# A change to a kernel

A Trainium2 kernel in raw Bass. Each change is traced through the code before it is run; then its result is given, and at the end why.

## The kernel

This version passes the check below. Parts that the changes do not touch are left out, as marked.

~~~python
import numpy as np
import concourse.bass as bass
from concourse import mybir
from contextlib import ExitStack
F32, I32, F16, BF16 = mybir.dt.float32, mybir.dt.int32, mybir.dt.float16, mybir.dt.bfloat16
ALU, ACT = mybir.AluOpType, mybir.ActivationFunctionType
def gnn_kernel(nc, x, src, dst, edge_attr, W, b, w1, b1, w2, b2, wg, bg, wu, bu, out):
    P = 128
    N, D = x.shape
    E = src.shape[0]
    DE = edge_attr.shape[1]
    K = P - 2
    GT = 4
    T_REAL = -(-E // K)
    T = -(-T_REAL // (2 * GT)) * 2 * GT
    G = T // GT
    STEPS = G // 2
    R = 5
    RSTEPS = G // R
    assert RSTEPS * R == G
    SLOTS = T * P
    LAST_ROWS = E - (T_REAL - 1) * K
    NODE_GROUP = GT * P
    NG = -(-N // NODE_GROUP)
    NG_LAST_P = (N - (NG - 1) * NODE_GROUP) // GT
    PAIRS = NG // 2
# ... lines 27 to 36 left out
    key_rows = dram("key_rows", (T, P), F32)
# ... lines 38 to 40 left out
    x1_tab = dram("x1_tab", (SLOTS + N, D), F32)
    def slots_of(tab, g):
        return tab[bass.ds(g * (GT * P), GT * P), :].rearrange("(t s) d -> s t d", s=P)
# ... lines 44 to 46 left out
    with ctx:
        def sb(name, shape, dt=F32):
            return ctx.enter_context(nc.sbuf_tensor(name, shape, dt))
        def sem(name):
            return ctx.enter_context(nc.semaphore(name))
        bank = [ctx.enter_context(nc.psum_tensor(f"bank{i}", [P, 512], F32)) for i in range(8)]
        ident = sb("ident", [P, P])
        before = sb("before", [P, P])
        ones = sb("ones", [P, 512])
        onesb = sb("onesb", [P, P], BF16)
        zerosb = sb("zerosb", [P, 512], BF16)
        iota_i = sb("iota_i", [P, HI], I32)
        iota_h = sb("iota_h", [P, HI], F16)
        node_i = sb("node_i", [P, HI], I32)
        edge_i = sb("edge_i", [P, 2, K], I32)
# ... lines 62 to 68 stand in the diff
        bias_rest = sb("bias_rest", [P, 4, D])
        bias_part = sb("bias_part", [P, 4, D], BF16)
        bias3 = sb("bias3", [P, 4, D], BF16)
        plain_h = sb("plain_h", [P, D])
        B_B, B_B2, B_BG, B_BU = range(4)
# ... lines 74 to 76 left out
        QK, QS, QD, QB, QF, QL = range(6)
# ... lines 78 to 87 left out
        cols = sb("cols", [P, 4, T])
# ... lines 89 to 92 left out
        rdst, weight0, weight1 = sb("rdst", [P, T]), sb("weight0", [P, T]), sb("weight1", [P, T])
# ... lines 94 to 104 left out
        s_consts, s_mask0, s_load, s_idx_ld, s_chain = (sem(n) for n in ("s_consts", "s_mask0", "s_load", "s_idx_ld", "s_chain"))
        s_prefill, s_pe0, s_act0 = (sem(n) for n in ("s_prefill", "s_pe0", "s_act0"))
        s_wt = sem("s_wt")
        s_keys, s_tab = sem("s_keys"), sem("s_tab")
        s_hot, s_hot_used = sem("s_hot"), sem("s_hot_used")
        s_pool_turn = sem("s_pool_turn")
        s_act_turn = sem("s_act_turn")
# ... lines 112 to 130 left out
        PT = 2 * GT
# ... lines 132 to 141 left out
        norm_n, norm_e = Norm("norm_n", 2 * PT), Norm("norm_e", R * GT)
        sN = {n: sem("n_" + n) for n in ("z1", "st1", "norm", "x1", "T", "Tev", "O", "h", "z2", "out", "out_v")}
        sN_x, sN_x1st, sN_outst = ([sem(f"n_{n}_{q}") for q in range(2)] for n in ("x", "x1st", "outst"))
        sH_xs, sH_st = ([sem(f"h_{n}{u}") for u in range(4)] for n in ("xs", "st"))
        s_hids = sem("h_ids")
        sA = {n: sem("a_" + n) for n in ("ids", "w", "flw", "part", "partev")}
        sA_xs, sA_tab = ([sem(f"a_{n}{u}") for u in range(4)] for n in ("xs", "tab"))
        s_carry0, s_carry1, s_cst0, s_cst1, s_cpe0, s_cpe1 = (sem(n) for n in ("s_carry0", "s_carry1", "s_cst0", "s_cst1", "s_cpe0", "s_cpe1"))
        AT = (0, 1, 0, 1, 2)
        bx1, bz, bh = view(1, R, "groups"), view(1, R, "groups"), view(1, R, "groups")
        baT = view(1, 3, "rows")
        bS, bxs = view(1, R, "groups"), view(1, R, "groups")
        bkey, bxd = view(1, R, "rows"), view(1, R, "groups")
        sB = {n: sem("b_" + n) for n in ("ids", "S", "A", "Aev", "O", "h", "z", "x1")}
# ... lines 156 to 162 stand in the diff
        cfl = sb("cfl", [P, 2, GT, 2])
        sC = {n: sem("c_" + n) for n in ("ids", "cfl", "T", "sT", "dT", "eT", "H", "h", "G", "g", "M", "m", "part", "partev")}
        sC_xs, sC_xd, sC_ea, sC_st = ([sem(f"c_{n}{u}") for u in range(2)] for n in ("xs", "xd", "ea", "st"))
        dms, dkey, dS, dxd, daT, dh, dz, dout = bxs, bkey, bS, bxd, baT, bh, bz, bx1
        dxT = turned[:, 0:3, :]
        sD = {n: sem("d_" + n) for n in ("ids", "S", "A", "Aev", "T", "Tev", "O", "h", "z", "out")}
        sD_ms, sD_key, sD_xd, sD_st = ([sem(f"d_{n}{u}") for u in range(R)] for n in ("ms", "key", "xd", "st"))
        block = ctx.enter_context(nc.Block())
        def steps(eng, body, count=STEPS):
            body(0)
            with eng.Fori(1, count - 1) as s:
                body(s)
            body(count - 1)
# ... lines 176 to 194 left out
        def first(s):
            return isinstance(s, int) and s == 0
        def before_pair(k, n):
            return isinstance(k, int) and k < n
        def free(eng, semaphore, g, back):
            if not (isinstance(g, int) and g < back):
                eng.wait_ge(semaphore, g - back + 1)
        def back3(u):
            return next(d for d in range(1, R + 1) if AT[(u - d) % R] == AT[u])
        class Chain:
            def __init__(self, eng, semaphore, share=0):
                self.eng, self.semaphore, self.share, self.base, self.used = eng, semaphore, share, 0, 0
            def begin(self, s):
                self.base, self.used = s * self.share, 0
            def link(self, ins, beside=None, n=0):
                self.used += 1
                ins.then_inc(self.semaphore, 1)
                if beside is not None:
                    beside(n)
                self.eng.wait_ge(self.semaphore, self.base + self.used)
            def end(self):
                assert self.used <= self.share, self.used
                if self.used < self.share:
                    self.eng.sem_inc(self.semaphore, self.share - self.used)
        def inv_sqrt(chain, y, v_, mhalf, tmp, beside=None, n=0):
            nc.vector.tensor_scalar(mhalf, v_, -0.5, None, ALU.mult)
            chain.link(nc.vector.tensor_scalar(y.bitcast(I32), v_.bitcast(I32), -0.5, float(0x5F3759DF), ALU.mult, ALU.add), beside, n)
            for i in range(3):
                chain.link(nc.vector.tensor_tensor(tmp, y, y, ALU.mult), beside, n + 3 * i + 1)
                chain.link(nc.vector.tensor_tensor(tmp, tmp, mhalf, ALU.mult), beside, n + 3 * i + 2)
                chain.link(nc.vector.scalar_tensor_tensor(y, tmp, 1.5, y, ALU.add, ALU.mult), beside, n + 3 * i + 3)
        @block.vector
        def _(v):
            prep = Chain(v, s_chain)
            link = prep.link
            nc.vector.memset(dst_i[:, :, :], int(NO_KEY))
            nc.vector.memset(src_i[:, :, :], 0)
            nc.vector.memset(next_i[:, :], int(NO_KEY))
# ... lines 233 to 243 stand in the diff
            nc.vector.tensor_copy(rows[:, QS, :, 0:K], src_i[:, :, :])
            nc.vector.tensor_copy(prev_f[:, :], prev_i[:, :])
            nc.vector.tensor_copy(next_f[:, :], next_i[:, :])
            link(nc.vector.tensor_copy(key[:, :, 0:K], dst_i[:, :, :]))
            nc.vector.tensor_copy(key[:, :, K:K + 1], key[:, :, 0:1])
            link(nc.vector.tensor_copy(key[:, :, K + 1:P], key[:, :, K - 1:K]))
            mark["keys"] = prep.used
# ... lines 251 to 253 left out
            nc.vector.tensor_tensor(rows[:, QB, :, 0:1], key[:, :, 0:1], prev_f[:, :].unsqueeze(2), ALU.not_equal)
# ... lines 255 to 297 left out
            nc.vector.tensor_scalar(hi_i[:, :], ckey, 0.5 - P / 2, 1.0 / P, ALU.add, ALU.mult)
            nc.vector.reciprocal(weight1[:, :], cols[:, QD, :])
            nc.vector.tensor_scalar(tmp_c[:, :], cols[:, QD, :], 1.0, None, ALU.max)
            link(nc.vector.tensor_scalar(valid[:, :], ckey, NO_KEY, None, ALU.is_lt))
            mark["deg"] = prep.used
            nc.vector.tensor_tensor(idx_dst[:, :], ckey, valid[:, :], ALU.mult)
            nc.vector.tensor_tensor(cols[:, QB, :], cols[:, QB, :], valid[:, :], ALU.mult)
            nc.vector.tensor_copy(hi_f[:, :], hi_i[:, :])
            link(nc.vector.scalar_tensor_tensor(weight1[:, :], weight1[:, :], 0.5, valid[:, :], ALU.mult, ALU.mult))
            link(nc.vector.scalar_tensor_tensor(lo_f[:, :], hi_f[:, :], -float(P), ckey, ALU.mult, ALU.add))
            link(nc.vector.scalar_tensor_tensor(cols[:, QB, :], ckey, -SKIP, cols[:, QB, :], ALU.add, ALU.mult))
            nc.vector.tensor_scalar(idx_out[:, :], cols[:, QB, :], SKIP, None, ALU.add)
# ... lines 310 to 316 stand in the diff
            for n in (1, 2):
                link(nc.vector.tensor_copy(bias_part[:, :, :], bias_rest[:, :, :]))
                for w in range(4):
                    nc.vector.scalar_tensor_tensor(bias3[:, w, :], bias_part[:, w, :], third_m[:, n:n + 1], bias3[:, w, :], ALU.mult, ALU.add)
# ... lines 321 to 323 left out
            mark["weights"] = prep.used
            v.wait_ge(s_act0, 1)
            def sums(nm, lo, hi, beside=lambda i: None):
                tmp, st = nm.tmp, nm.st
                nc.vector.tensor_tensor(tmp[:, 0, lo:hi], st[:, lo:hi, 1], st[:, lo:hi, 4], ALU.add)
                nc.vector.tensor_tensor(tmp[:, 1, lo:hi], st[:, lo:hi, 1], st[:, lo:hi, 4], ALU.subtract)
                chain.link(nc.vector.tensor_tensor(tmp[:, 2, lo:hi], st[:, lo:hi, 2], st[:, lo:hi, 5], ALU.add), beside, 0)
                nc.vector.tensor_scalar(nm.mean[:, lo:hi], tmp[:, 0, lo:hi], 0.5, None, ALU.mult)
                chain.link(nc.vector.scalar_tensor_tensor(tmp[:, 3, lo:hi], tmp[:, 1, lo:hi], D / 4.0, tmp[:, 1, lo:hi], ALU.mult, ALU.mult), beside, 1)
                chain.link(nc.vector.tensor_tensor(tmp[:, 3, lo:hi], tmp[:, 3, lo:hi], tmp[:, 2, lo:hi], ALU.add), beside, 2)
                chain.link(nc.vector.tensor_scalar(nm.var[:, lo:hi], tmp[:, 3, lo:hi], 1.0 / D, EPS, ALU.mult, ALU.add), beside, 3)
                inv_sqrt(chain, nm.rstd[:, lo:hi], nm.var[:, lo:hi], nm.mhalf[:, lo:hi], tmp[:, 0, lo:hi], beside, 4)
            def stats(nm, at, z, n):
                for t in range(n):
                    ins = nc.vector.bn_stats(nm.st[:, at + t, :], z[:, t, :])
                return ins
            def normalize(nm, at, dest, z, n):
                for t in range(n):
                    ins = nc.vector.tensor_scalar(dest[:, t, :], z[:, t, :], nm.mean[:, at + t:at + t + 1],
                                                  nm.rstd[:, at + t:at + t + 1], ALU.subtract, ALU.mult)
                return ins
            def first_sum(j, q):
                k = j * 2 + q
                v.wait_ge(sN_x[q], 32 * (j + 1))
                if not before_pair(k, 2):
                    v.wait_ge(sN["x1"], 2 * (k - 1))
                nc.vector.tensor_tensor(nz[q], nx[q], plain_h[:, :].unsqueeze(1).to_broadcast([P, PT, D]),
                                        ALU.add).then_inc(sN["z1"], 1)
            def first_stat(k, q, t):
                if t == 0:
                    v.wait_ge(sN["z1"], k + 1)
                ins = nc.vector.bn_stats(norm_n.st[:, t, :], nz[q][:, t, :])
                if t == PT - 1:
                    ins.then_inc(sN["st1"], 1)
            def nodes(j, q, here=True, ahead=True, beside=lambda i: None, shared=False):
                k = j * 2 + q
                there = not before_pair(k, 2)
                if there:
                    v.wait_ge(sN["h"], 2 * (k - 1))
                    if not before_pair(k, 4):
                        v.wait_ge(sN["out"], k - 3)
                    if shared and not before_pair(k, STEPS + 2):
                        v.wait_ge(sN["out_v"], k - 1 - STEPS)
                    nc.vector.tensor_tensor(nz2[q], nx1[q], nh[q], ALU.add).then_inc(sN["z2"], 1)
                    v.wait_ge(sN["z2"], k - 1)
                    chain.link(stats(norm_n, PT, nz2[q], PT))
                if here:
                    v.wait_ge(sN["st1"], k + 1)
                lo, hi = 0 if here else PT, 2 * PT if there else PT
                if not before_pair(k, 2):
                    v.wait_ge(sN["x1"], 2 * (k - 1))
                if not before_pair(k, 4):
                    v.wait_ge(sN["out"], k - 3)
                if shared and not before_pair(k, STEPS + 1):
                    v.wait_ge(sN["out_v"], k - STEPS)
# ... lines 379 to 387 left out
                nc.vector.scalar_tensor_tensor(shift_n[q][:, lo:hi], norm_n.mean[:, lo:hi], -1.0, norm_n.rstd[:, lo:hi],
                                               ALU.mult, ALU.mult).then_inc(sN["norm"], 1)
                if shared:
                    v.wait_ge(sN_outst[q], 32 * (j - 1))
                    normalize(norm_n, PT + GT, nout[q][:, GT:PT, :], nz2[q][:, GT:PT, :], GT).then_inc(sN["out_v"], 1)
            def hot(s, u, t):
# ... lines 394 to 396 left out
                at = g * GT + t
# ... lines 398 to 401 left out
            chain = Chain(v, sem("s_chain_h"), share=16)
# ... lines 403 to 439 left out
            chain = Chain(v, sem("s_chain_a"), share=18)
            def edge_weights(s, turn_, q):
                for u in range(2):
# ... lines 443 to 447 left out
                    nc.vector.tensor_tensor(weight0[0:K, bass.ds(g * GT, GT)], tabs[0:K, slot, :, 0],
                                            rdst[0:K, bass.ds(g * GT, GT)], ALU.mult).then_inc(sA["w"], 1)
                for u in range(2):
                    g = s * 2 + u
                    v.wait_ge(sA["w"], g + 1)
                    nc.vector.tensor_tensor(flw[:, 2 * q + u, :, :], firstlast[:, bass.ds(g * GT, GT), :],
                                            weight0[:, bass.ds(g * GT, GT)].unsqueeze(2).to_broadcast([P, GT, 2]),
                                            ALU.mult).then_inc(sA["flw"], 1)
            def step_a(s, j, q):
                chain.begin(s)
                end = isinstance(s, int)
                nodes(j, q, not (end and s == STEPS - 1), not (end and s >= STEPS - 2), shared=True)
                if not (end and s < 2):
                    edge_weights(s - 2, turns_a(j, q) - 1, q)
                chain.end()
            steps_a(v, step_a)
            chain.begin(STEPS)
# ... lines 465 to 470 stand in the diff
                nc.vector.tensor_tensor(chain_a[:, 0, 1:T], lk, wh[:, 0:T - 1], ALU.mult)
                nc.vector.tensor_tensor(chain_b[:, 0, 1:T], lk, part[:, 1, 0:T - 1], ALU.mult)
                nc.vector.tensor_tensor(chain_a[:, 1, 0:T - 1], lk, wh[:, 1:T], ALU.mult)
                link(nc.vector.tensor_tensor(chain_b[:, 1, 0:T - 1], lk, part[:, 0, 1:T], ALU.mult))
                nc.vector.tensor_tensor_scan(carry[:, 0, 1:T], chain_a[:, 0, 1:T], chain_b[:, 0, 1:T], 0.0, ALU.mult, ALU.add)
                link(nc.vector.tensor_tensor_scan(carry[:, 1, 0:T - 1][:, ::-1], chain_a[:, 1, 0:T - 1][:, ::-1],
                                                  chain_b[:, 1, 0:T - 1][:, ::-1], 0.0, ALU.mult, ALU.add))
# ... lines 478 to 528 stand in the diff
                if n is not None:
                    v.wait_ge(sC_st[u], 16 * n)
                nc.vector.scalar_tensor_tensor(cm[:, u, :, :].rearrange("p t d -> p (t d)"), cg[:, u, :, :].rearrange("p t d -> p (t d)"),
                                               1.0, bank[5][:, :], ALU.add, ALU.mult).then_inc(sC["m"], 1)
            def step_c(s):
                for u in range(2):
                    g = s * 2 + u
                    if not first(s):
                        v.wait_ge(sC["part"], g - 1)
                    nc.vector.tensor_tensor(cfl[:, u, :, :], firstlast[:, bass.ds(g * GT, GT), :],
                                            weight1[:, bass.ds(g * GT, GT)].unsqueeze(2).to_broadcast([P, GT, 2]),
                                            ALU.mult).then_inc(sC["cfl"], 1)
                    v.wait_ge(sC["T"], g + 1)
                    if not first(s):
                        v.wait_ge(sC["G"], g - 1)
                    nc.vector.tensor_copy(cdT[:, u, :], bank[1][:, :]).then_inc(sC["dT"], 1)
                    if not (first(s) and u == 0):
                        n = s if u == 1 else s - 1
                        early = first(s) or (isinstance(s, int) and s == 1 and u == 0)
                        product_c(g - 1, 1 - u, None if early else n)
            step_c(0)
            step_c(1)
# ... lines 551 to 564 stand in the diff
                turn()
                nc.scalar.activation(part[:, :, bass.ds(g * GT, GT)].rearrange("p a t -> p t a"),
                                     bank[b0 + u][:, 0:2 * GT].rearrange("p (t a) -> p t a", a=2), ACT.Copy).then_inc(s_partev, 1)
            def nodes(j, q, here=True, shared=False):
                k = j * 2 + q
                act.wait_ge(sN["norm"], k + 1)
                if here:
# ... lines 572 to 574 left out
                    for t in range(PT):
                        ins = nc.scalar.activation(nx1[q][:, t, :], nz[q][:, t, :], ACT.Identity, bias=shift_n[q][:, t:t + 1],
                                                   scale=rstd_n[q][:, t:t + 1])
                        if t % GT == GT - 1:
                            ins.then_inc(sN["x1"], 1)
                def keep_turned(w):
                    act.wait_ge(sN["T"], 2 * k + w + 1)
                    if not before_pair(k, 2):
                        act.wait_ge(sN["O"], 2 * k + w - 3)
                    nc.scalar.activation(nx1T[q][:, w, :], bank[w][:, :], ACT.Copy).then_inc(sN["Tev"], 1)
# ... lines 585 to 592 left out
                if there:
# ... lines 594 to 597 left out
                    if shared:
                        ins.then_inc(sN["out"], 1)
                if here:
                    keep_turned(1)
                if there and not shared:
                    second_norm(GT, PT).then_inc(sN["out"], 1)
                if here:
                    if there:
                        act.wait_ge(sN["z2"], k - 1)
                    for w in range(2):
                        act.wait_ge(sN["O"], 2 * k + w + 1)
                        nc.scalar.activation(nh[q][:, w * GT:(w + 1) * GT, :].rearrange("p t d -> p (t d)"), bank[2 + w][:, :],
                                             ACT.Silu).then_inc(sN["h"], 1)
# ... lines 611 to 620 left out
            def tanh_b(g, u):
                act.wait_ge(sB["O"], g + 1)
                free(act, sB["z"], g, R)
                nc.scalar.activation(bh[:, u, :, :].rearrange("p t d -> p (t d)"), bank[3 + AT[u]][:, :], ACT.Tanh).then_inc(sB["h"], 1)
            def step_b(s):
                for u in range(R):
                    g = s * R + u
                    act.wait_ge(sB["A"], g + 1)
                    free(act, sB["O"], g, back3(u))
                    nc.scalar.activation(baT[:, AT[u], :], bank[AT[u]][:, :], ACT.Copy).then_inc(sB["Aev"], 1)
# ... lines 631 to 637 left out
            def gates_c(g, u):
                early = isinstance(g, int) and g < 2
                act.wait_ge(sC["H"], g + 1)
# ... lines 641 to 643 left out
                act.wait_ge(sC["G"], g + 1)
                if not early:
                    act.wait_ge(sC["m"], g - 1)
                nc.scalar.activation(cg[:, u, :, :].rearrange("p t d -> p (t d)"), bank[4][:, :], ACT.Tanh, scale=0.5).then_inc(sC["g"], 1)
            def step_c(s):
                for u in range(2):
                    g = s * 2 + u
                    act.wait_ge(sC["T"], g + 1)
# ... lines 652 to 658 stand in the diff
                        keep_part(g - 2, u, sC["part"], sC["partev"], 6)
            step_c(0)
            step_c(1)
            with act.Fori(2, STEPS) as s:
                step_c(s)
            gates_c(G - 1, 1)
            for u in range(2):
                keep_part(G - 2 + u, u, sC["part"], sC["partev"], 6)
            def silu_d(g, u):
                act.wait_ge(sD["O"], g + 1)
                free(act, sD["z"], g, R)
                nc.scalar.activation(dh[:, u, :, :].rearrange("p t d -> p (t d)"), bank[6 + u % 2][:, :], ACT.Silu).then_inc(sD["h"], 1)
            def step_d(s):
                for u in range(R):
                    g = s * R + u
                    free(act, sD["O"], g, back3(u))
                    act.wait_ge(sD["T"], g + 1)
                    nc.scalar.activation(dxT[:, AT[u], :], bank[3 + AT[u]][:, :], ACT.Copy).then_inc(sD["Tev"], 1)
                    act.wait_ge(sD["A"], g + 1)
                    nc.scalar.activation(daT[:, AT[u], :], bank[AT[u]][:, :], ACT.Copy).then_inc(sD["Aev"], 1)
                    if not (first(s) and u == 0):
# ... lines 680 to 682 left out
            with act.Fori(2, RSTEPS) as s:
                step_d(s)
            silu_d(G - 1, R - 1)
        @block.tensor
        def _(pe):
            mm = nc.tensor.matmul
# ... lines 689 to 695 stand in the diff
                for n, col in enumerate((scan_lo[:, c, K - 1:K], scan_hi[:, c, 0:1], tile_flags[:, c, 0:1], tile_flags[:, c, 1:2])):
                    at = (n % 2) * 2 * P + c * P
                    ins = transpose(bank[n // 2][0:1, at:at + P], col)
            ins.then_inc(s_pe0, 1)
            pe.wait_ge(s_chain, mark["lines"])
# ... lines 701 to 703 left out
            mm(bank[3][:, :], ones[0:1, 0:P], line[0:1, 2:4, :].rearrange("o a b -> o (a b)"), start=True, stop=True).then_inc(s_pe0, 1)
# ... lines 705 to 710 left out
            pe.wait_ge(s_chain, mark["weights"])
            def bias_mm(dest, n):
                return mm(dest, onesb[:, :], bias3[:, n, :].unsqueeze(1).to_broadcast([P, GT, D]), start=True, stop=False)
            def tile_at(t):
                return slice(t * P, (t + 1) * P)
            def nodes(j, q):
                k = j * 2 + q
                for w in range(2):
                    pe.wait_ge(sN["x1"], 2 * k + w + 1)
                    if not before_pair(k, 1):
                        pe.wait_ge(sN["Tev"], 2 * k + w - 1)
                    for t in range(GT):
                        ins = transpose(bank[w][:, tile_at(t)], nx1[q][:, w * GT + t, :])
                    ins.then_inc(sN["T"], 1)
                for w in range(2):
                    pe.wait_ge(sN["Tev"], 2 * k + w + 1)
                    if not before_pair(k, 1):
                        pe.wait_ge(sN["h"], 2 * k + w - 1)
# ... lines 729 to 731 left out
                    ins.then_inc(sN["O"], 1)
# ... lines 733 to 740 left out
            mm(bank[7][:, 0:HI], zerosb[:, 0:P], zerosb[:, 0:HI], start=False, stop=True).then_inc(s_pe0, 1)
            pe.wait_ge(s_chain, mark["counts"])
            mm(bank[5][:, 0:HI], before[:, :], tab[:, 0, :], start=True, stop=True)
            mm(bank[6][:, 0:HI], ones[:, 0:P], tab[:, 0, :], start=True, stop=True).then_inc(s_pe0, 1)
# ... lines 745 to 778 left out
            def out_b(g, u):
                pe.wait_ge(sB["Aev"], g + 1)
# ... lines 781 to 785 left out
                ins.then_inc(sB["O"], 1)
            def step_b(s):
                for u in range(R):
                    g = s * R + u
                    pe.wait_ge(sB_xs[u], 16 * (s + 1))
                    pe.wait_ge(sB["S"], g + 1)
# ... lines 792 to 794 left out
                    ins.then_inc(sB["A"], 1)
# ... lines 796 to 802 left out
            pe.wait_ge(sB["h"], G)
            pe.wait_ge(s_carry0, 1)
            def transposes_c(s, u):
# ... lines 806 to 813 left out
                for t in range(GT):
                    transpose(bank[0][:, tile_at(t)], cxs[:, u, t, :])
                for t in range(GT):
                    transpose(bank[1][:, tile_at(t)], cxd[:, u, t, :])
                for t in range(GT):
                    ins = transpose(bank[2][0:DE, tile_at(t)], cea[:, u, t, :])
                ins.then_inc(sC["T"], 1)
            def messages_c(g, u):
                for n in ("sT", "dT", "eT"):
                    pe.wait_ge(sC[n], g + 1)
                later = not (isinstance(g, int) and g == 0)
                if later:
# ... lines 826 to 837 stand in the diff
                if later:
                    pe.wait_ge(sC["m"], g)
                pe.wait_ge(sC["h"], g + 1)
                bias_mm(bank[5][:, :], B_B2)
                for t in range(GT):
                    ins = mm(bank[5][:, tile_at(t)], chT[:, u, tile_at(t)], w2sb[:, :], start=False, stop=t == GT - 1)
                ins.then_inc(sC["M"], 1)
            def part_c(g, u):
                pe.wait_ge(sC["m"], g + 1)
                pe.wait_ge(sC["cfl"], g + 1)
                if not (isinstance(g, int) and g < 2):
# ... lines 849 to 868 left out
            pe.wait_ge(sC["partev"], G)
            carry_mm(s_cpe1)
            def out_d(g, u):
                pe.wait_ge(sD["Tev"], g + 1)
                pe.wait_ge(sD["Aev"], g + 1)
# ... lines 874 to 879 left out
                ins.then_inc(sD["O"], 1)
            def step_d(s):
                for u in range(R):
                    g = s * R + u
                    pe.wait_ge(sD_xd[u], 16 * (s + 1))
# ... lines 885 to 887 left out
                    ins.then_inc(sD["T"], 1)
                    pe.wait_ge(sD_ms[u], 16 * (s + 1))
                    pe.wait_ge(sD["S"], g + 1)
# ... lines 891 to 893 left out
                    ins.then_inc(sD["A"], 1)
# ... lines 895 to 900 left out
            out_d(G - 1, R - 1)
        @block.sync
        def _(sp):
            sp.wait_ge(s_prefill, 1)
# ... lines 905 to 908 left out
                sp.dma_start(tile[C1_TILES - 1:C1_TILES, 1, 0:LAST_ROWS],
                             lst[(T_REAL - 1) * K:E].rearrange("(t i) -> t i", t=1)).then_inc(s_idx_ld, 16)
            with nc.allow_non_contiguous_dma(reason="one key per tile"):
                pairs = ((prev_i[1:P, 0:1], K - 1, P - 1), (prev_i[0:C1_TILES, 1:2], P * K - 1, C1_TILES),
# ... lines 913 to 920 stand in the diff
            for n, ap in ((B_B, b), (B_B2, b2), (B_BG, bg), (B_BU, bu)):
                sp.dma_start(bias_in[:, n, :], ap.unsqueeze(0).to_broadcast([P, D])).then_inc(s_load, 16)
            sp.wait_ge(s_chain, mark["keys"])
            sp.dma_start(key_rows[0:P, :], rows[:, QK, 0, :]).then_inc(s_keys, 16)
            sp.dma_start(key_rows[P:T, :], rows[0:T - P, QK, 1, :]).then_inc(s_keys, 16)
            def load_nodes(j, q):
                for w in range(2):
                    g = (j * 2 + q) * 2 + w
                    parts = NG_LAST_P if isinstance(g, int) and g == NG - 1 else P
                    sp.dma_start(nx[q][0:parts, w * GT:(w + 1) * GT, :].rearrange("p j d -> p (j d)"),
                                 nodes_of(x, g, 0, parts)).then_inc(sN_x[q], 16)
            def store_nodes(j, q, tile, table, base, s_done, groups=(0, 1)):
                for w in groups:
                    g = (j * 2 + q) * 2 + w
                    parts = NG_LAST_P if isinstance(g, int) and g == NG - 1 else P
                    sp.dma_start(nodes_of(table, g, base, parts),
                                 tile[0:parts, w * GT:(w + 1) * GT, :].rearrange("p j d -> p (j d)")).then_inc(s_done, 16)
            def nodes(j, q, here=True, ahead=True, shared=False):
                k = j * 2 + q
                if ahead:
                    sp.wait_ge(sN["z1"], k + 1)
                    load_nodes(j + 1, q)
                if here:
                    sp.wait_ge(sN["x1"], 2 * (k + 1))
                    store_nodes(j, q, nx1[q], x1_tab, SLOTS, sN_x1st[q])
                if not before_pair(k, 2):
                    sp.wait_ge(sN["out"], k - 1)
                    store_nodes(j - 1, q, nout[q], out, 0, sN_outst[q], (0,))
                    if shared:
                        sp.wait_ge(sN["out_v"], k + 1 - STEPS)
# ... lines 951 to 953 left out
            def step_h(s, j, q):
                for u in range(2):
                    slot = 2 * q + u
                    sp.wait_ge(sH_xs[slot], 64 * (j + 1))
                    sp.dma_start(slots_of(src_feat, s * 2 + u), xs[:, slot, :, :]).then_inc(sH_st[slot], 16)
# ... lines 959 to 969 left out
            def load_a(s, u, slot):
                free(sp, sA["part"], s * 2 + u, 4)
                sp.dma_start(axs[:, slot, :, :], slots_of(src_feat, s * 2 + u)).then_inc(sA_xs[slot], 16)
            def step_a(s, j, q):
                end = isinstance(s, int)
# ... lines 975 to 977 left out
                nodes(j, q, not (end and s == STEPS - 1), not (end and s >= STEPS - 3), True)
# ... lines 979 to 982 left out
            with sp.Fori(1, HALF - 2) as i:
                body(i * 2 + 1, i + HALF + 1, 0)
                body(i * 2 + 2, i + HALF + 1, 1)
            for s in range(STEPS - 4, STEPS):
                body(s, (s + STEPS) // 2, (s + STEPS) % 2)
            nodes(STEPS, 0, False, False, True)
            for u in range(2):
                load_a(STEPS - 1, u, 2 + u)
            sp.wait_ge(s_carry0, 1)
            for side in range(2):
                for c, n in ((0, P), (1, T - P)):
                    sp.dma_start(src_feat.rearrange("(t s) d -> t s d", s=P)[c * P:c * P + n, K + side, :],
                                 carry_rows[0:n, side, c, :]).then_inc(s_cst0, 16)
            sp.wait_ge(s_cst0, 64)
            sp.wait_ge(s_keys, 32)
            def load_b(s, u):
                g = s * R + u
                free(sp, sB["S"], g, R)
                sp.dma_start(bkey[:, u, :], key_rows[bass.ds(g * GT, GT), :].rearrange("t s -> (t s)").unsqueeze(0)
                             .to_broadcast([P, GT * P])).then_inc(sB_key[u], 16)
                free(sp, sB["A"], g, R)
                sp.dma_start(bxs[:, u, :, :], slots_of(src_feat, g)).then_inc(sB_xs[u], 16)
            def store_b(s, u):
                g = s * R + u
                sp.wait_ge(sB["x1"], g + 1)
                sp.dma_start(slots_of(x1_tab, g), bx1[:, u, :, :]).then_inc(sB_st[u], 16)
            def step_b(s):
                if not (isinstance(s, int) and s == RSTEPS - 1):
                    for u in range(R):
                        load_b(s + 1, u)
                if not first(s):
# ... lines 1014 to 1020 left out
            for u in range(R):
                sp.wait_ge(sB_st[u], 16 * RSTEPS)
            def load_c(s, u):
# ... lines 1024 to 1026 left out
                sp.dma_start(cxd[:, u, :, :], slots_of(x1_tab, g)).then_inc(sC_xd[u], 16)
                at = g * (GT * K)
                if isinstance(g, int) and g == G - 1:
                    full = T_REAL - 1 - g * GT
                    sp.dma_start(cea[0:K, u, 0:full, :],
                                 edge_attr[at:at + full * K, :].rearrange("(t i) d -> i t d", i=K)).then_inc(sC_ea[u], 16)
                    sp.dma_start(cea[0:LAST_ROWS, u, full, :], edge_attr[at + full * K:E, :]).then_inc(sC_ea[u], 16)
                else:
                    sp.dma_start(cea[0:K, u, :, :],
                                 edge_attr[bass.ds(at, GT * K), :].rearrange("(t i) d -> i t d", i=K)).then_inc(sC_ea[u], 16)
            def store_c(g, u):
                sp.wait_ge(sC["m"], g + 1)
                sp.dma_start(slots_of(messages, g), cm[:, u, :, :]).then_inc(sC_st[u], 16)
            def step_c(s):
                for u in range(2):
                    if not (isinstance(s, int) and s == STEPS - 1):
                        load_c(s + 1, u)
                    if not (first(s) and u == 0):
# ... lines 1045 to 1051 stand in the diff
            step_c(STEPS - 1)
            store_c(G - 1, 1)
            for u in range(2):
                sp.wait_ge(sC_st[u], 16 * STEPS)
            sp.wait_ge(s_carry1, 1)
            for side in range(2):
                for c, n in ((0, P), (1, T - P)):
                    sp.dma_start(messages.rearrange("(t s) d -> t s d", s=P)[c * P:c * P + n, K + side, :],
                                 carry_rows[0:n, side, c, :]).then_inc(s_cst1, 16)
# ... lines 1061 to 1078 stand in the diff
                for u in range(R):
                    load_residual_d(s + 1, u)
            step_d(0)
            with sp.Fori(1, RSTEPS - 1) as s:
                step_d(s)
            for u in range(R):
                sp.wait_ge(sD_st[u], 64 * RSTEPS)
        @block.gpsimd
        def _(pool):
# ... lines 1088 to 1100 left out
            def take_ids(ids, idx, s, u, s_ids, n=2, slot=None):
                g = s * n + u
                nc.gpsimd.tensor_copy(ids[:, u if slot is None else slot, :], idx[:, bass.ds(g * GT, GT)]).then_inc(s_ids, 1)
                pool.wait_ge(s_ids, g + 1)
                turn()
            def gather(dest, table, ids, u, t, s_done):
                nc.gpsimd.indirect_dma_start(dest, None, table, bass.IndirectOffsetOnAxis(ap=ids[:, u, t:t + 1], axis=0)
                                             ).then_inc(s_done, 16)
# ... lines 1109 to 1133 left out
            def step_b(s):
                for u in range(R):
                    if not first(s):
                        pool.wait_ge(sB["z"], s * R + u - R + 1)
# ... lines 1138 to 1142 left out
            for u in range(R):
                pool.wait_ge(sB_st[u], 16 * RSTEPS)
# ... lines 1145 to 1157 left out
            def step_d(s):
                for u in range(R):
                    if not first(s):
                        pool.wait_ge(sD_st[u], 64 * s)
                        turn()
                    take_ids(ids_d, idx_out, s, u, sD["ids"], R)
                    pool.wait_ge(sD["out"], s * R + u + 1)
                    turn()
                    for t in range(GT):
                        nc.gpsimd.indirect_dma_start(out[:, :], bass.IndirectOffsetOnAxis(ap=ids_d[:, u, t:t + 1], axis=0),
                                                     dout[:, u, t, :], None, bounds_check=N - 1, oob_is_err=False
                                                     ).then_inc(sD_st[u], 16)
# ... lines 1170 to 1186 left out
~~~

## The check

Each version is built for the chip and then run in the instruction-level simulator with its race detector on. The run must end, and the outputs must be finite and agree with the reference within bounds. A version can fail by a data race, a semaphore race, a deadlock, NaN or inf, wrong values, a read of memory that it has not written, or a refusal by the build. The simulator fills memory that was never written with NaN and refuses most reads of bytes that still belong to an earlier tile.

## Change 1, to the kernel above

~~~diff
--- before.py
+++ after.py
@@ -62,7 +62,7 @@
         third_m = sb("third_m", [P, 3])
         Wsb, WT = sb("Wsb", [P, D]), sb("WT", [P, D])
         w1s, w1d, w1e = sb("w1s", [P, D]), sb("w1d", [P, D]), sb("w1e", [DE, D])
-        wgs, wgd, wge = sb("wgs", [P, D]), sb("wgd", [P, D]), sb("wge", [DE, D])
+        wgs, wgd, wge = sb("wgs", [P, D]), sb("wgd", [P, D]), sb("wge", [P, D])
         w2sb, wux, wua = sb("w2sb", [P, D]), sb("wux", [P, D]), sb("wua", [P, D])
         b1c = sb("b1c", [P, 1])
         bias_in = sb("bias_in", [P, 4, D])
@@ -156,7 +156,7 @@
         sB_xs, sB_key, sB_xd, sB_st = ([sem(f"b_{n}{u}") for u in range(R)] for n in ("xs", "key", "xd", "st"))
         cxs, cxd, cea = sb("cxs", [P, 2, GT, D]), sb("cxd", [P, 2, GT, D]), sb("cea", [P, 2, GT, DE])
         turned = sb("turned", [P, 4, GT * P])
-        csT, cdT, ceT = turned[:, 0:2, :], turned[:, 2:4, :], sb("ceT", [DE, 2, GT * P])
+        csT, cdT, ceT = turned[:, 0:2, :], turned[:, 2:4, :], sb("ceT", [P, 2, GT * P])
         per = 2 * GT * P
         chT = tab_flat[:, 0:per].rearrange("p (u e) -> p u e", u=2)
         cg, cm = (tab_flat[:, n * per:(n + 1) * per].rearrange("p (u t d) -> p u t d", u=2, t=GT) for n in (1, 2))
@@ -233,11 +233,14 @@
             link(nc.vector.memset(prev_i[:, :], int(NO_KEY)))
             nc.vector.memset(prev_i[0:1, 0:1], -1).then_inc(s_prefill, 1)
             nc.vector.memset(cea[:, :, :, :], 0.0)
+            nc.vector.memset(ceT[:, :, :], 0.0)
+            nc.vector.memset(wge[:, :], 0.0).then_inc(s_prefill, 1)
             nc.vector.memset(onesb[:, :], 1.0)
             nc.vector.memset(zerosb[:, :], 0.0)
             nc.vector.memset(weight0[:, :], 1.0)
             nc.vector.memset(carry[:, :, :], 0.0)
             link(nc.vector.memset(rows[:, :, :, :], 0.0))
+            link(nc.vector.memset(ceT[DE:DE + 1, :, :], 1.0))
             mark["fills"] = prep.used
             v.wait_ge(s_idx_ld, 16 * 10)
             key = rows[:, QK, :, :]
@@ -310,7 +313,7 @@
             inv_sqrt(prep, rdst[:, :], tmp_c[:, :], half_c[:, :], scr_c[:, :])
             link(nc.vector.tensor_tensor(rdst[:, :], rdst[:, :], valid[:, :], ALU.mult))
             mark["idx"] = prep.used
-            v.wait_ge(s_load, 16 * 15)
+            v.wait_ge(s_load, 16 * 16)
             link(nc.vector.tensor_copy(bias_part[:, :, :], bias_in[:, :, :]))
             nc.vector.tensor_scalar(bias3[:, :, :], bias_part[:, :, :], third_m[:, 0:1], None, ALU.mult)
             link(nc.vector.tensor_tensor(bias_rest[:, :, :], bias_in[:, :, :], bias_part[:, :, :], ALU.subtract))
@@ -465,6 +468,58 @@
             nodes(STEPS, 0, False, False, shared=True)
             edge_weights(STEPS - 2, HALF - 1, 0)
             edge_weights(STEPS - 1, HALF, 1)
+            def select(S, keys, weights, s, u, s_key, s_used, s_out):
+                g = s * R + u
+                v.wait_ge(s_key[u], 16 * (s + 1))
+                free(v, s_used, g, R)
+                for t in range(GT):
+                    at = g * GT + t
+                    ins = nc.vector.tensor_scalar(S[:, u, t, :], keys[:, u, t * P:(t + 1) * P], cols[:, QK, bass.ds(at, 1)],
+                                                  weights[:, bass.ds(at, 1)], ALU.is_equal, ALU.mult)
+                ins.then_inc(s_out, 1)
+            def edge_layer(begin, keys, S, weights, xd, h, z, dest, sem_of, s_key, s_xd, xd_count, s_st, st_count, s_done):
+                def residual(s, u):
+                    g = s * R + u
+                    v.wait_ge(s_xd[u], xd_count * (s + 1))
+                    v.wait_ge(sem_of["h"], g + 1)
+                    free(v, s_done, g, R)
+                    nc.vector.tensor_tensor(z[:, u, :, :], xd[:, u, :, :], h[:, u, :, :], ALU.add).then_inc(sem_of["z"], 1)
+                def statistics(s, u):
+                    v.wait_ge(sem_of["z"], s * R + u + 1)
+                    return stats(norm_e, u * GT, z[:, u, :, :], GT)
+                def norms(s, u, count):
+                    for w in range(u, u + count):
+                        if not (isinstance(s, int) and s == 0):
+                            v.wait_ge(s_st[w], st_count * s)
+                        normalize(norm_e, w * GT, dest[:, w, :, :], z[:, w, :, :], GT).then_inc(s_done, 1)
+                def step(s):
+                    chain.begin(s)
+                    behind = not first(s)
+                    for u in range(R):
+                        select(S, keys, weights, s, u, s_key, sem_of["A"], sem_of["S"])
+                        if behind:
+                            if u:
+                                statistics(s - 1, u - 1)
+                            residual(s - 1, u)
+                    if behind:
+                        chain.link(statistics(s - 1, R - 1))
+                        sums(norm_e, 0, R * GT)
+                        norms(s - 1, 0, R)
+                    chain.end()
+                if begin:
+                    step(0)
+                    return
+                step(1)
+                with v.Fori(2, RSTEPS) as s:
+                    step(s)
+                chain.begin(RSTEPS)
+                v.wait_ge(s_done, G - R)
+                for u in range(R):
+                    residual(RSTEPS - 1, u)
+                for u in range(R):
+                    chain.link(statistics(RSTEPS - 1, u))
+                    sums(norm_e, u * GT, (u + 1) * GT)
+                    norms(RSTEPS - 1, u, 1)
             def carries(s_partev, s_cpe, s_carry):
                 v.wait_ge(s_partev, G)
                 lk, wh = linked[:, 1:T], whole
@@ -478,51 +533,12 @@
                 v.sem_inc(s_cpe, 1)
                 v.wait_ge(s_cpe, 2)
                 nc.vector.tensor_copy(carry_rows[:, :, :, :].rearrange("p a c d -> p (a c d)"), bank[6][:, :]).then_inc(s_carry, 1)
+            layer_b = (bkey, bS, weight0, bxd, bh, bz, bx1, sB, sB_key, sB_xd, 64, sB_st, 16, sB["x1"])
+            chain = Chain(v, sem("s_chain_b"), share=16)
+            v.wait_ge(sN["out"], PAIRS)
+            edge_layer(True, *layer_b)
             carries(sA["partev"], s_cpe0, s_carry0)
-            def select(S, keys, weights, s, u, s_key, s_used, s_out):
-                g = s * R + u
-                v.wait_ge(s_key[u], 16 * (s + 1))
-                free(v, s_used, g, R)
-                for t in range(GT):
-                    at = g * GT + t
-                    ins = nc.vector.tensor_scalar(S[:, u, t, :], keys[:, u, t * P:(t + 1) * P], cols[:, QK, bass.ds(at, 1)],
-                                                  weights[:, bass.ds(at, 1)], ALU.is_equal, ALU.mult)
-                ins.then_inc(s_out, 1)
-            def edge_layer(keys, S, weights, xd, h, z, dest, sem_of, s_key, s_xd, xd_count, s_st, st_count, s_done):
-                def residual(s, u):
-                    g = s * R + u
-                    v.wait_ge(s_xd[u], xd_count * (s + 1))
-                    v.wait_ge(sem_of["h"], g + 1)
-                    free(v, s_done, g, R)
-                    nc.vector.tensor_tensor(z[:, u, :, :], xd[:, u, :, :], h[:, u, :, :], ALU.add).then_inc(sem_of["z"], 1)
-                def statistics(s, u):
-                    v.wait_ge(sem_of["z"], s * R + u + 1)
-                    return stats(norm_e, u * GT, z[:, u, :, :], GT)
-                def step(s, ahead=True):
-                    chain.begin(s)
-                    behind = not first(s)
-                    for u in range(R):
-                        if ahead:
-                            select(S, keys, weights, s, u, s_key, sem_of["A"], sem_of["S"])
-                        if behind:
-                            if u:
-                                statistics(s - 1, u - 1)
-                            residual(s - 1, u)
-                    if behind:
-                        chain.link(statistics(s - 1, R - 1))
-                        sums(norm_e, 0, R * GT)
-                        for u in range(R):
-                            if not (isinstance(s, int) and s == 1):
-                                v.wait_ge(s_st[u], st_count * (s - 1))
-                            normalize(norm_e, u * GT, dest[:, u, :, :], z[:, u, :, :], GT).then_inc(s_done, 1)
-                    chain.end()
-                step(0)
-                step(1)
-                with v.Fori(2, RSTEPS) as s:
-                    step(s)
-                step(RSTEPS, False)
-            chain = Chain(v, sem("s_chain_b"), share=16)
-            edge_layer(bkey, bS, weight0, bxd, bh, bz, bx1, sB, sB_key, sB_xd, 64, sB_st, 16, sB["x1"])
+            edge_layer(False, *layer_b)
             def product_c(g, u, n):
                 v.wait_ge(sC["M"], g + 1)
                 v.wait_ge(sC["g"], g + 1)
@@ -551,14 +567,16 @@
             with v.Fori(2, STEPS) as s:
                 step_c(s)
             product_c(G - 1, 1, STEPS - 1)
+            layer_d = (dkey, dS, weight1, dxd, dh, dz, dout, sD, sD_key, sD_xd, 16, sD_st, 64, sD["out"])
+            chain = Chain(v, sem("s_chain_d"), share=16)
+            edge_layer(True, *layer_d)
             carries(sC["partev"], s_cpe1, s_carry1)
-            chain = Chain(v, sem("s_chain_d"), share=16)
-            edge_layer(dkey, dS, weight1, dxd, dh, dz, dout, sD, sD_key, sD_xd, 16, sD_st, 64, sD["out"])
+            edge_layer(False, *layer_d)
         @block.scalar
         def _(act):
             def turn():
                 act.sem_inc(s_act_turn, 1)
-            act.wait_ge(s_load, 16 * 15)
+            act.wait_ge(s_load, 16 * 16)
             nc.scalar.activation(plain_h[:, :], bias_in[:, B_B, :], ACT.Tanh).then_inc(s_act0, 1)
             def keep_part(g, u, s_part, s_partev, b0):
                 act.wait_ge(s_part, g + 1)
@@ -652,7 +670,7 @@
                     if not first(s):
                         act.wait_ge(sC["G"], g - 1)
                     nc.scalar.activation(csT[:, u, :], bank[0][:, :], ACT.Copy).then_inc(sC["sT"], 1)
-                    nc.scalar.activation(ceT[:, u, :], bank[2][0:DE, :], ACT.Copy).then_inc(sC["eT"], 1)
+                    nc.scalar.activation(ceT[0:DE, u, :], bank[2][0:DE, :], ACT.Copy).then_inc(sC["eT"], 1)
                     if not (first(s) and u == 0):
                         gates_c(g - 1, 1 - u)
                     if not first(s):
@@ -689,7 +707,7 @@
             def transpose(dest, src_, parts=P):
                 return nc.tensor.transpose(dest, src_, ident[0:parts, 0:parts])
             pe.wait_ge(s_consts, 1)
-            pe.wait_ge(s_load, 16 * 15)
+            pe.wait_ge(s_load, 16 * 16)
             transpose(bank[6][:, 0:P], Wsb[:, :]).then_inc(s_wt, 1)
             pe.wait_ge(s_chain, mark["scans"])
             for c in range(2):
@@ -826,12 +844,11 @@
                     pe.wait_ge(sC["h"], g)
                 mm(bank[3][:, :], w1s[:, :], csT[:, u, :], start=True, stop=False)
                 mm(bank[3][:, :], w1d[:, :], cdT[:, u, :], start=False, stop=False)
-                mm(bank[3][:, :], w1e[:, :], ceT[:, u, :], start=False, stop=True).then_inc(sC["H"], 1)
+                mm(bank[3][:, :], w1e[:, :], ceT[0:DE, u, :], start=False, stop=True).then_inc(sC["H"], 1)
                 if later:
                     pe.wait_ge(sC["g"], g)
-                bias_mm(bank[4][:, :], B_BG)
                 for t in range(GT):
-                    mm(bank[4][:, tile_at(t)], csT[:, u, tile_at(t)], wgs[:, :], start=False, stop=False)
+                    mm(bank[4][:, tile_at(t)], csT[:, u, tile_at(t)], wgs[:, :], start=t == 0, stop=False)
                     mm(bank[4][:, tile_at(t)], cdT[:, u, tile_at(t)], wgd[:, :], start=False, stop=False)
                     ins = mm(bank[4][:, tile_at(t)], ceT[:, u, tile_at(t)], wge[:, :], start=False, stop=t == GT - 1)
                 ins.then_inc(sC["G"], 1)
@@ -913,8 +930,9 @@
                          (next_i[:, 0:1], K, P), (next_i[0:C1_TILES - 1, 1:2], (P + 1) * K, C1_TILES - 1))
                 for tile, at, n in pairs:
                     sp.dma_start(tile, dst[at:at + (n - 1) * K + 1].unsqueeze(1)[::K, :]).then_inc(s_idx_ld, 16)
+            sp.wait_ge(s_prefill, 2)
             for tile, ap in ((Wsb[:, :], W), (w1s[:, :], w1[0:D, :]), (w1d[:, :], w1[D:2 * D, :]), (w1e[:, :], w1[2 * D:, :]),
-                             (wgs[:, :], wg[0:D, :]), (wgd[:, :], wg[D:2 * D, :]), (wge[:, :], wg[2 * D:, :]),
+                             (wgs[:, :], wg[0:D, :]), (wgd[:, :], wg[D:2 * D, :]), (wge[0:DE, :], wg[2 * D:, :]), (wge[DE:DE + 1, :], bg.unsqueeze(0)),
                              (w2sb[:, :], w2), (wux[:, :], wu[0:D, :]), (wua[:, :], wu[D:, :]),
                              (b1c[:, :], b1.unsqueeze(1))):
                 sp.dma_start(tile, ap).then_inc(s_load, 16)
@@ -1045,7 +1063,19 @@
                         store_c(s * 2 + u - 1, 1 - u)
             for u in range(2):
                 load_c(0, u)
+            def load_keys_d(s, u):
+                g = s * R + u
+                free(sp, sD["S"], g, R)
+                sp.dma_start(dkey[:, u, :], key_rows[bass.ds(g * GT, GT), :].rearrange("t s -> (t s)").unsqueeze(0)
+                             .to_broadcast([P, GT * P])).then_inc(sD_key[u], 16)
+            def load_residual_d(s, u):
+                g = s * R + u
+                free(sp, sD["z"], g, R)
+                sp.dma_start(dxd[:, u, :, :], slots_of(x1_tab, g)).then_inc(sD_xd[u], 16)
             step_c(0)
+            for u in range(R):
+                load_keys_d(0, u)
+                load_residual_d(0, u)
             with sp.Fori(1, STEPS - 2) as s:
                 step_c(s)
             step_c(STEPS - 2)
@@ -1061,18 +1091,12 @@
             sp.wait_ge(s_cst1, 64)
             def load_d(s, u):
                 g = s * R + u
-                free(sp, sD["S"], g, R)
-                sp.dma_start(dkey[:, u, :], key_rows[bass.ds(g * GT, GT), :].rearrange("t s -> (t s)").unsqueeze(0)
-                             .to_broadcast([P, GT * P])).then_inc(sD_key[u], 16)
+                if not first(s):
+                    load_keys_d(s, u)
                 free(sp, sD["A"], g, R)
                 sp.dma_start(dms[:, u, :, :], slots_of(messages, g)).then_inc(sD_ms[u], 16)
-            def load_residual_d(s, u):
-                g = s * R + u
-                free(sp, sD["z"], g, R)
-                sp.dma_start(dxd[:, u, :, :], slots_of(x1_tab, g)).then_inc(sD_xd[u], 16)
             for u in range(R):
                 load_d(0, u)
-                load_residual_d(0, u)
             def step_d(s):
                 for u in range(R):
                     load_d(s + 1, u)
~~~

### Trace

**Step 1. The hunks in order.**
- Hunk 1: `wge` grows from `[DE, D]` to `[P, D]`.
- Hunk 2: `ceT` grows from `DE` to `P` partitions, same bytes per partition.
- Hunk 3: memsets of `ceT` and `wge` to 0, with a second `s_prefill` increment. A memset of `ceT[DE:DE+1]` to 1.0 as an extra link on `s_chain`.
- Hunks 4, 6, 8: waits on `s_load` go from 240 to 256.
- Hunk 5: `select` and `edge_layer` move above `carries`. `edge_layer` gets `begin`, and its tail runs per group.
- Next: step 0 of layer B runs before `carries(sA["partev"], ...)`, behind a new wait `sN["out"] >= PAIRS`. Layer D likewise runs step 0 before its `carries`.
- ACT copies into `ceT[0:DE]`. PE reads `ceT[0:DE]` for `w1e`, drops the `B_BG` bias matmul, and uses `start=t == 0` in bank 4.
- SP: a wait on `s_prefill >= 2`, and `wge` loaded by two DMAs. D key and residual loads for step 0 move up behind `step_c(0)`, and `load_d` skips keys at step 0.

**Step 2. Is the s_load count right?** The list had Wsb, w1s, w1d, w1e, wgs, wgd, wge, w2sb, wux, wua, b1c: 11 entries, plus 4 biases, 15 in all. One more gives 16, so 256 is reached exactly. All three printed waits changed together.

**Step 3. Can `s_prefill >= 2` hang, or be met wrongly?** Vector runs the `prev_i` memset (value 1), the `cea` and `ceT` memsets, then `wge` (value 2). No foreign wait stands between them; the first is `v.wait_ge(s_idx_ld, 16 * 10)`, later on. SP issues the index loads before its new wait. Both increments come from Vector's strict FIFO queue, so `>= 1` is still met by the first. The DMAs into `wge[0:DE]` and `wge[DE:DE+1]` follow the zero fill through this wait.

**Step 4. Who writes ceT before PE reads 128 rows?** Vector zeroes all rows. `link(rows memset)` then waits for completion, and row DE becomes 1.0 inside another link. PE passes `pe.wait_ge(s_chain, mark["weights"])`, far above those counts. ACT rewrites only rows 0 to DE-1, behind `sC["T"]`, which PE raises after that wait. Rows above DE stay zero against zero rows of `wge`, so no NaN enters the product. The marks are recorded from `prep.used`, so the extra link shifts them consistently.

The memset starts at partition DE. DE comes from `edge_attr.shape[1]` and its value is not printed. The Trainium skill does not give a start-partition rule for a memset, so the legality of that start remains open.

**Step 5. Is bank 4 right without the bias matmul?** At t=0 the first matmul has start=True. As the Trainium skill's PSUM page says, that clears the bits of the whole 2 KiB bank on the written quadrants, here all four. t=0 overwrites columns 0..127, and its next two matmuls add. At t=1 the first matmul has start=False with clear bits on columns 128..255: it overwrites, then two add. t=2 and t=3 behave the same. The bias arrives as 1.0 * bg from row DE, once per slot. `pe.wait_ge(sC["g"], g)` still precedes the group, and the removed matmul took no wait with it. Values hold.

**Step 6. What does step 0 of layer B wait for now?** Vector's order after the node phase is:
- `v.wait_ge(sN["out"], PAIRS)`
- `edge_layer(True, *layer_b)`, which calls `step(0)` and then `select(..., 0, 0, ...)`
- inside it `v.wait_ge(s_key[u], 16 * (s + 1))`, that is `sB_key[0] >= 16`
- only then `carries(sA["partev"], s_cpe0, s_carry0)`, whose last copy does `.then_inc(s_carry, 1)`.

The first wait looks satisfiable: the node pairs reach ACT and SP without `s_carry0`. Question: who raises `sB_key[0]`, and behind what?

**Step 7. Follow sB_key on SP.** The printed increment is in `load_b`: `sp.dma_start(bkey[:, u, :], ...).then_inc(sB_key[u], 16)`. SP's program order is: last `load_a`, then `sp.wait_ge(s_carry0, 1)`, the four carry stores on `s_cst0`, `sp.wait_ge(s_cst0, 64)`, `sp.wait_ge(s_keys, 32)`, and only after these `def load_b`. Being defined there, it can emit nothing earlier in SP's stream. `step_b(s)` calls `load_b(s + 1, u)`, so the step 0 calls are among lines 1014 to 1020, which are left out but also lie behind the wait.

With values: Vector sits at `sB_key[0] >= 16` with the semaphore at 0. SP sits at `s_carry0 >= 1` with 0, and `s_carry0` is raised only by Vector's later copy. PE also has `pe.wait_ge(s_carry0, 1)` further on, but that only adds a waiter.

**Step 8. Could another queue load the step 0 keys?** If some left-out line preloaded `bkey` for step 0, `load_b(0, u)` would have to skip its key DMA or the counts would exceed `16 * (s + 1)`. `load_b` carries no such condition, whereas the diff gives `load_d` exactly one: `if not first(s): load_keys_d(s, u)`. No hunk splits or moves B's key loads, and nothing in the old order needed keys before the carries. The cycle is therefore closed on the printed lines.

**Step 9. Layer D for comparison.** SP issues `load_keys_d(0, u)` and `load_residual_d(0, u)` after `step_c(0)`, before `sp.wait_ge(s_carry1, 1)`. Vector's `select` for D step 0 needs `sD_key[u] >= 16`, which arrives without `s_carry1`. No cycle exists there. Whether `dxd` shares bytes with a C buffer depends on the left-out `view` lines.

**Step 10. The new tail of edge_layer.** In `step(s)`, `norms(s - 1, 0, R)` waits `st_count * (s - 1)` for s >= 2 and nothing at s = 1, as before. The tail waits `s_done >= G - R`, does the five residuals, and then for each u links once, plus the sums and inv_sqrt links. That is 15 per group, 75 in all, above share 16. However, `end()` is not called there and no later step uses that chain, so the assertion is not reached. Inside a step, 1 + 4 + 10 = 15 fits 16.

**Step 11. Weighing.** Loads, prefill, padded `ceT`, bank 4 and the D side hold on the printed lines. The unseen DE leaves a small chance of a build refusal at the memset of partition DE. Certain on every schedule is the cycle: Vector waits for B's keys before the carries, and SP waits for the carries before loading those keys. The forecast is a hang at the start of layer B.

Verdict before the run: it deadlocks (chance of passing: 4 in 100).

### Result

The version deadlocked.

~~~text
DeadlockException: Deadlock detected!
simulate(): machine quiescent with 28 timeline(s) still parked — deadlock:
  core 0 I-1856: parked on SemWait { wait: SyncWait { sync_type: semaphore, id: 173, ant_name: Some("b_key0"), wait_mode: sem_ge_imm, wait_value: Some(16), wait_reg: None }, receive_overhead_ns: 7 }
  core 0 I-4070: parked on SemWait { wait: SyncWait { sync_type: semaphore, id: 162, ant_name: Some("b_A"), wait_mode: sem_ge_imm, wait_value: Some(1), wait_reg: None }, receive_overhead_ns: 8 }
[cut]
~~~

## Trying a fix

Steps 6 to 8 found this fault. The message's `b_key0` at 16 is Vector's wait in `select` for `sB_key[0]`; `b_A` at 1 is ACT's first wait in `step_b`, a consequence. The rest is cut. Keys for step 0 must load before SP waits for `s_carry0`.

~~~diff
--- before.py
+++ after.py
@@ -1007,4 +1007,13 @@
             for u in range(2):
                 load_a(STEPS - 1, u, 2 + u)
+            sp.wait_ge(s_keys, 32)
+            sp.wait_ge(sA["partev"], G)
+            def load_keys_b(s, u):
+                g = s * R + u
+                free(sp, sB["S"], g, R)
+                sp.dma_start(bkey[:, u, :], key_rows[bass.ds(g * GT, GT), :].rearrange("t s -> (t s)").unsqueeze(0)
+                             .to_broadcast([P, GT * P])).then_inc(sB_key[u], 16)
+            for u in range(R):
+                load_keys_b(0, u)
             sp.wait_ge(s_carry0, 1)
             for side in range(2):
@@ -1013,10 +1022,8 @@
                                  carry_rows[0:n, side, c, :]).then_inc(s_cst0, 16)
             sp.wait_ge(s_cst0, 64)
-            sp.wait_ge(s_keys, 32)
             def load_b(s, u):
                 g = s * R + u
-                free(sp, sB["S"], g, R)
-                sp.dma_start(bkey[:, u, :], key_rows[bass.ds(g * GT, GT), :].rearrange("t s -> (t s)").unsqueeze(0)
-                             .to_broadcast([P, GT * P])).then_inc(sB_key[u], 16)
+                if not first(s):
+                    load_keys_b(s, u)
                 free(sp, sB["A"], g, R)
                 sp.dma_start(bxs[:, u, :, :], slots_of(src_feat, g)).then_inc(sB_xs[u], 16)
~~~

Each `sB_key[u]` reaches 16 before SP waits for `s_carry0`, and `load_b` adds nothing to it at step 0, so later counts hold. The wait for `sA["partev"]` at G needs no carry and puts the writes to `bkey` behind layer A's reads. The left-out calls likely pass a literal 0 for step 0. The main risks are an overlap among the unprinted views, the start at partition DE, and a fault that the deadlock hid. Chance of passing: 73 in 100.

The patched version passed the check.

The text before the run is too strong in two places. SP only issues the five key loads before its wait for `s_carry0`, and a `sB_key[u]` may reach 16 while SP stands at that wait. Moving the loads up SP's stream is also only one way out: putting Vector's first selection back behind `carries` would break the cycle too. The pass confirms that step 0's keys can load without the carries; the patched version was not run on a chip. It cures the cycle, but `sp.wait_ge(sA["partev"], G)` adds order that the cycle did not call for. Step 0's selection gives up its overlap with layer A's last parts. The need for that wait rests on unprinted views, and the literal 0 was a guess at left-out calls. No hunk was tested alone.

## Why change 1 failed

The deciding rule comes from the code: each engine's stream passes its waits in order. The old order kept it safe, because Vector ran `carries` before its first `select`, so SP got past `s_carry0` and then loaded the keys. The architecture page of the Trainium skill gives each engine its own instruction stream, synchronized only through semaphores, so a chip would hang as well (not run).

The trace in hindsight. The forecast of a deadlock was right, by the real cause. Steps 6 and 7 decided it.

Step 1 is false in "Hunks 4, 6, 8: waits on `s_load` go from 240 to 256": counted in the diff's order, the three waits are in hunks 4, 7 and 9. The verdict does not rest on this.

Steps 7 and 8 placed the step 0 calls of `load_b` in left-out lines and inferred that no other queue loads the keys; the deadlock bears this out. Step 4's doubt about the memset starting at partition DE and step 9's about `dxd` are settled for the check: the patched version keeps both and passes. It also keeps the bank 4 change of step 5. What a chip does with them is not run.

To carry over. When a change moves one engine's work ahead of the instruction that raises a semaphore, take each wait in the moved work and find its increment in the other engine's stream. If that increment stands, directly or through further waits, behind a wait on the semaphore that the moved work now precedes, and that wait cannot be met without the increment the moved work now precedes, as `sB_key` stood behind `s_carry0` here, the two engines wait for each other. Either the work that raises the increment must be freed from that wait, or the moved work must go back.
